# A change to a kernel

A Trainium2 kernel in raw Bass. Each change is traced through the code before it is run; then its result is given, and at the end why.

## The inputs

The reference program's inputs, by name, type and shape:

~~~text
x: float32 [64, 32, 128]
cond_1024: float32 [64, 128]
L0_cond_Wx: float32 [128, 128]
L0_cond_Wh: float32 [128, 128]
L0_cond_b: float32 [128]
L0_ffn_ws1: float32 [128, 128]
L0_ffn_bs1: float32 [128]
L0_ffn_ws2: float32 [128, 128]
L0_ffn_bs2: float32 [128]
L0_ffn_We1: float32 [31, 128, 128]
L0_ffn_Be1: float32 [31, 128]
L0_ffn_We2: float32 [31, 128, 128]
L0_ffn_Be2: float32 [31, 128]
L0_ffn_Wr: float32 [128, 31]
L0_ffn_br: float32 [31]
L1_cond_gate_w: float32 [384, 4]
L1_cond_gate_b: float32 [4]
L1_cond_time_w: float32 [128, 8]
L1_cond_time_b: float32 [8]
L1_cond_ew1: float32 [4, 128, 512]
L1_cond_eb1: float32 [4, 512]
L1_cond_ew2: float32 [4, 512, 128]
L1_cond_eb2: float32 [4, 128]
L1_cond_sw1: float32 [128, 512]
L1_cond_sb1: float32 [512]
L1_cond_sw2: float32 [512, 128]
L1_cond_sb2: float32 [128]
L1_ffn_gate_w: float32 [8, 128]
L1_ffn_w1: float32 [8, 128, 512]
L1_ffn_b1: float32 [8, 512]
L1_ffn_w2: float32 [8, 512, 128]
L1_ffn_b2: float32 [8, 128]
~~~

## The kernel

This version passes the check below. Parts that the changes do not touch are left out, as marked.

~~~python
from contextlib import ExitStack
import concourse.bass as bass
from concourse import mybir
ACT = mybir.ActivationFunctionType
ALU = mybir.AluOpType
AX = mybir.AxisListType.X
F32 = mybir.dt.float32
F32R = mybir.dt.float32r
B, T, D = 64, 32, 128
NT = B * T
P = 128
TILES = NT // P
C0 = 512
J0 = NT // C0
C1 = 1024
J1 = NT // C1
E0, K0 = 31, 3
N0 = E0 + 1
EC, KC = 4, 2
NC_ = EC + 1
EF, KF = 8, 2
FC = 4
GW = 32
T_HEAD = T_WRIST = T // 3
NEG = -3.0e38
TAKEN = 3.0e38
R_B0 = 0
R_BC = R_B0 + N0
R_BF = R_BC + NC_ * FC
R_YC = R_BF + EF * FC
R_YF = R_YC + NC_
R_GF = R_YF + EF
ROWS = R_GF + EF
F0, F1 = ([("F", j, f) for f in range(FC)] for j in range(2))
SLOTS = {("c", True): F0 + [("A", 0, 0)] + F1 + [("X", 0, 0)],
         ("c", False): F0 + F1,
         ("f", True): F0[:2] + [("R", 0, 0)] + F0[2:] + F1[:2] + [("X", 0, 0)] + F1[2:],
         ("f", False): F0 + F1}
ALL = ((0, C1), (0, C1))
SEES = [ALL, ALL, ((0, T_HEAD * B), ((T_HEAD + T_WRIST) * B - C1, C1)), ((T_HEAD * B, C1), (0, C1)), ALL]
LAG0 = 3
N_SMALL = 15
N_WC = 3 + EC
N_WF = 1 + EF
LAG1 = 2
def build(nc, x, cond, Wx, Wh, rb, ws1, bs1, ws2, bs2, We1, Be1, We2, Be2, Wr, br,
          cgw, cgb, ctw, ctb, ew1, eb1, ew2, eb2, sw1, sb1, sw2, sb2, fgw, fw1, fb1, fw2, fb2, out):
    ctx = ExitStack()
    with ctx:
        def sb(name, shape, dt):
            return ctx.enter_context(nc.sbuf_tensor(name, shape, dt))
        def sem(name):
            return ctx.enter_context(nc.semaphore(name))
        nat = sb("nat", [P, TILES, D], F32)
        c_f = sb("c_f", [P, NT], F32)
        x_f = sb("x_f", [P, NT], F32)
        h_f = sb("h_f", [P, NT], F32)
        in_hi = sb("in_hi", [P, NT], F32R)
        in_lo = sb("in_lo", [P, NT], F32R)
        raw1 = sb("raw1", [P, N0 * D], F32)
        raw2 = sb("raw2", [P, N0 * D], F32)
        rawc1 = sb("rawc1", [P, NC_ * FC * P], F32)
        rawc2 = sb("rawc2", [P, NC_ * FC * P], F32)
        w1h0 = sb("w1h0", [P, 2, D], F32R)
        w1l0 = sb("w1l0", [P, 2, D], F32R)
        w2h0 = sb("w2h0", [P, 2, D], F32R)
        w2l0 = sb("w2l0", [P, 2, D], F32R)
        w1h = sb("w1h", [P, FC * P], F32R)
        w1l = sb("w1l", [P, FC * P], F32R)
        w2h = sb("w2h", [P, FC * P], F32R)
        w2l = sb("w2l", [P, FC * P], F32R)
        hid = sb("hid", [P, 2, C1], F32)
        hid_hi = sb("hid_hi", [P, 4, C1], F32R)
        hid_lo = sb("hid_lo", [P, 4, C1], F32R)
        yg = sb("yg", [P, 2, C1], F32)
        gates_T = sb("gates_T", [GW, NT], F32)
        gb = sb("gb", [P, NT], F32)
        gates_f = sb("gates_f", [P, TILES, EF], F32)
        gates_fT = sb("gates_fT", [P, P], F32)
# ... lines 80 to 122 left out
        ps = ctx.enter_context(nc.psum_tensor("ps", [P, 8, 512], F32))
        bank = lambda n: ps[:, n, :]
        pair = lambda n: ps[:, n:n + 2, :].rearrange("p a b -> p (a b)")
        gt_d = nc.dram_tensor("gt_d", (GW, NT), F32, kind="Internal").ap()
        gf_d = nc.dram_tensor("gf_d", (EF, NT), F32, kind="Internal").ap()
# ... lines 128 to 162 left out
        s_gTp = sem("s_gTp")
        s_gT = sem("s_gT")
        s_v = sem("s_v")
        s_w1hi0 = sem("s_w1hi0")
        s_w1lo0 = sem("s_w1lo0")
        s_w2hi0 = sem("s_w2hi0")
        s_w2lo0 = sem("s_w2lo0")
        s_z0 = sem("s_z0")
        s_hid0 = sem("s_hid0")
        s_hg0 = sem("s_hg0")
        s_hi0 = sem("s_hi0")
        s_lo0 = sem("s_lo0")
        s_y0 = sem("s_y0")
        s_x1 = sem("s_x1")
        s_x1hi = sem("s_x1hi")
        s_x1lo = sem("s_x1lo")
        s_b0 = sem("s_b0")
        s_b = sem("s_b")
        s_wv = sem("s_wv")
        s_wp = sem("s_wp")
        s_full = sem("s_full")
        s_hid = sem("s_hid")
        s_free = sem("s_free")
        s_lo = sem("s_lo")
        s_y = sem("s_y")
        s_yg = sem("s_yg")
        s_acc = sem("s_acc")
        s_agg = sem("s_agg")
        s_gc = sem("s_gc")
        s_c = sem("s_c")
        s_chi = sem("s_chi")
        s_clo = sem("s_clo")
        s_fin = sem("s_fin")
        s_outp = sem("s_outp")
        s_nat = sem("s_nat")
        SLOTS_C = sum(len(SLOTS["c", e == 0]) for e in range(NC_))
        ITEMS_C = NC_ * 2 * FC
        N_ITEMS0 = N0 * J0
        G0 = (h_f, gb)
        GC = h_f
        block = ctx.enter_context(nc.Block())
        x_v = x.rearrange("b (i s) d -> s b i d", s=2)
        out_v = out.rearrange("b (i s) d -> s b i d", s=2)
        def slot_base(phase, e):
            if isinstance(e, int) and e == 0:
                return 0 if phase == "c" else SLOTS_C
            usual, first = len(SLOTS[phase, False]), len(SLOTS[phase, True])
            return e * usual + ((0 if phase == "c" else SLOTS_C) + first - usual)
        def item_base(phase, e):
            return e * (2 * FC) + (0 if phase == "c" else ITEMS_C)
        def yg_base(phase, e):
            return e * 2 + (0 if phase == "c" else 2 * NC_)
        def experts(eng, count, body):
            body(0, True, False)
            with eng.Fori(1, count - 1) as e:
                body(e, False, False)
            body(count - 1, False, True)
        def last_of(phase, e):
            return ("c", NC_ - 1) if phase == "f" and isinstance(e, int) and e == 0 else (phase, e - 1)
        def sees(phase, e, j):
            return SEES[e][j] if phase == "c" else (0, C1)
        def acc_base(phase, e):
            return e * 2 + (0 if phase == "c" else 2 * (NC_ - 1))
        @block.sync
        def _(sp):
            def quarter(q):
                for s in range(2):
                    sp.dma_start(nat[64 * s:64 * s + 64, 4 * q:4 * q + 4, :],
                                 x_v[s, :, 4 * q:4 * q + 4, :]).then_inc(s_x[q], 16)
            sp.dma_start(cond_n[:], cond).then_inc(s_rnnw, 16)
            quarter(0)
            sp.dma_start(wh[:], Wh).then_inc(s_rnnw, 16)
            sp.dma_start(wr[:], Wr).then_inc(s_rt, 16)
            sp.dma_start(br_b[:], br.partition_broadcast(P)).then_inc(s_rt, 16)
            for q in range(1, 4):
                quarter(q)
            small = [(rows[R_B0:R_B0 + 1, :], bs1.unsqueeze(0)), (rows[R_B0 + 1:R_BC, :], Be1),
# ... lines 240 to 247 left out
            assert len(small) == N_SMALL
            for dst, src in small:
                sp.dma_start(dst, src).then_inc(s_small, 16)
            for dst, routed, shared in ((raw1, We1, ws1), (raw2, We2, ws2)):
                d = dst[:].rearrange("p (e f) -> p e f", f=D)
# ... lines 253 to 261 left out
            for q in range(4):
                cut = slice(q * C0, (q + 1) * C0)
                sp.wait_ge(s_gT, q + 1)
                sp.dma_start(gt_d[:, cut], gates_T[:, cut]).then_inc(s_gd, 16)
                sp.wait_ge(s_gd, 16 * (q + 1))
                sp.dma_start(G0[1][:, cut], gt_d[0:1, cut].broadcast_to([P, C0])).then_inc(s_g1[q], 16)
            def gates0_of(i, first):
                for par in range(2):
                    if not first:
                        sp.wait_ge(s_hg0, i * (2 * J0) + (par - 2) * J0)
                    elif par:
                        sp.wait_ge(s_hg0, J0)
                    else:
                        sp.wait_ge(s_inhi, 4)
                        sp.wait_ge(s_lgp, 4)
                        sp.wait_ge(s_inlo, 4)
                        sp.wait_ge(s_res, 4)
                    sp.dma_start(G0[par][:], gt_d[bass.ds(i * 2 + (par - 1), 1), :].broadcast_to([P, NT])
                                 ).then_inc(s_g0[par], 16)
            gates0_of(1, True)
            with sp.Fori(2, N0 // 2) as i:
                gates0_of(i, False)
            sp.wait_ge(s_w1lo0, N0)
            sp.wait_ge(s_w2lo0, N0)
            sp.dma_start(raw1[:].rearrange("p (e f) -> p e f", e=EF),
                         fw1.rearrange("e k f -> k e f")).then_inc(s_wf, 16)
            d = raw2[:].rearrange("p (e c f) -> p e c f", e=EF, c=FC)
            for e in range(EF):
                sp.dma_start(d[:, e, :, :], fw2[e].rearrange("(c p) f -> p c f", p=P)).then_inc(s_wf, 16)
            sp.wait_ge(s_free, SLOTS_C + SLOTS["f", True].index(("X", 0, 0)) + 1)
            gf_v = gf_d.rearrange("e (i t) -> i e t", t=P)
            for i in range(TILES):
                sp.dma_start(gf_v[i], gates_fT[i * EF:(i + 1) * EF, :]).then_inc(s_gd, 16)
            sp.wait_ge(s_gd, 16 * (4 + TILES))
            def gates_of(e, first):
                for j in range(J1):
                    if not first:
                        sp.wait_ge(s_yg, yg_base("f", e - 1) + (j + 1))
                    cut = slice(j * C1, (j + 1) * C1)
                    sp.dma_start(GC[:, cut], gf_d[bass.ds(e, 1), cut].broadcast_to([P, C1])).then_inc(s_gf[j], 16)
            gates_of(0, True)
            with sp.Fori(1, EF) as e:
                gates_of(e, False)
            for j in range(J1):
                sp.wait_ge(s_nat, j + 1)
# ... lines 307 to 311 left out
        def _(pool):
# ... lines 313 to 322 left out
            def lo0(e, par, which):
                raw, hi, lo, s_hi, s_lo = ((raw1, w1h0, w1l0, s_w1hi0, s_w1lo0),
                                           (raw2, w2h0, w2l0, s_w2hi0, s_w2lo0))[which]
                pool.wait_ge(s_hi, e + 1)
                nc.gpsimd.tensor_tensor(lo[:, par, :], raw[:, bass.ds(e * D, D)], hi[:, par, :].bitcast(F32),
                                        ALU.subtract).then_inc(s_lo, 1)
            for q in range(4):
                cut = slice(q * C0, (q + 1) * C0)
                pool.wait_ge(s_inhi, q + 1)
                nc.gpsimd.tensor_tensor(in_lo[:, cut], h_f[:, cut], in_hi[:, cut].bitcast(F32),
# ... lines 333 to 337 left out
            for q in range(4):
                cut = slice(q * C0, (q + 1) * C0)
                pool.wait_ge(s_h, T)
                nc.gpsimd.tensor_tensor(x_f[:, cut], x_f[:, cut], h_f[:, cut], ALU.add).then_inc(s_res, 1)
# ... lines 342 to 348 left out
            def w_lo(half, e, raws, count):
                hi, lo, raw = ((w1h, w1l, raws[0]), (w2h, w2l, raws[1]))[half // 2]
                at = half % 2 * 2 * P
                pool.wait_ge(s_wv, count)
                nc.gpsimd.tensor_tensor(lo[:, at:at + 2 * P], raw[:, bass.ds(e * (FC * P) + at, 2 * P)],
                                        hi[:, at:at + 2 * P].bitcast(F32), ALU.subtract).then_inc(s_wp, 1)
            def add(phase, e, j):
                acc = c_f if phase == "c" else x_f
                lo, hi = sees(phase, e, j)
                cut = slice(j * C1 + lo, j * C1 + hi)
                pool.wait_ge(s_yg, yg_base(phase, e) + j + 1)
                nc.gpsimd.tensor_tensor(acc[:, cut], acc[:, cut], yg[:, j, lo:hi], ALU.add).then_inc(s_acc, 1)
            for half in range(4):
                w_lo(half, 0, (rawc1, rawc2), half + 1)
            def body(phase):
                raws = (rawc1, rawc2) if phase == "c" else (raw1, raw2)
                wbase = 0 if phase == "c" else 4 * NC_
                def one(e, first, last):
                    late = phase == "f" and first
                    if not (phase == "c" and first):
                        w_lo(3, e, raws, e * 4 + (wbase + 4))
                    if not first:
                        add(phase, e - 1, 1)
                    if not last and not late:
                        add(phase, e, 0)
                    if not last or phase == "c":
                        nxt, src = (0, (raw1, raw2)) if last else (e + 1, raws)
                        for half in range(3):
                            w_lo(half, nxt, src, e * 4 + (wbase + 4 + half + 1))
                    if late:
                        add(phase, e, 0)
                return one
            for e in range(NC_):
                body("c")(e, e == 0, e == NC_ - 1)
            experts(pool, EF, body("f"))
        @block.scalar
        def _(act):
            act.dma_start(wx[:], Wx).then_inc(s_rnnw, 16)
            act.dma_start(rb_c[:], rb.unsqueeze(1)).then_inc(s_rnnw, 16)
            act.wait_ge(s_cond, 2)
            nc.scalar.activation(silu_e[:], cond2[:], ACT.Exp, scale=-1.0).then_inc(s_silue, 1)
            def route_exp(q, cut, n, shifts):
                act.wait_ge(s_shift, shifts)
                nc.scalar.activation(ex[:, cut, 0:n], g_r1[:, cut, 0:n], ACT.Exp).then_inc(s_ex, 1)
            def w_hi0(par, cut, which):
                raw, hi, s = ((raw1, w1h0, s_w1hi0), (raw2, w2h0, s_w2hi0))[which]
                act.wait_ge(s_w0, 64)
                nc.scalar.activation(hi[:, par, :], raw[:, cut], ACT.Copy).then_inc(s, 1)
            act.wait_ge(s_rnnw, 64)
            for t in range(T):
                act.wait_ge(s_step, t + 1)
                nc.scalar.activation(h_f[:, t * B:(t + 1) * B], ps[:, t % 2, 0:B], ACT.Tanh,
                                     bias=rb_c[:, 0:1]).then_inc(s_h, 1)
                if t % 8 == 5 and t > 8:
                    q = t // 8 - 1
                    route_exp(q, slice(4 * q, 4 * q + 4), E0, q + 1)
                if t == T - 2:
                    w_hi0(0, slice(0, D), 0)
                    w_hi0(0, slice(0, D), 1)
            def item0(n, i, m, last):
                e_par, j = m // J0, m % J0
                act.wait_ge(s_z0, n + 1)
                if isinstance(n, int) and 2 <= n < J0 + 2:
                    act.wait_ge(s_lo0, n - 1)
                elif not (isinstance(n, int) and n < 2):
                    act.wait_ge(s_hg0, n - (J0 + 1))
                e = i * 2 + e_par
                if j == 0:
                    act.wait_ge(s_b0, e + 1)
                nc.scalar.activation(hid[:, m % 2, 0:C0], bank(4 + m % 4), ACT.Gelu,
                                     bias=bias0_cur[:, e_par:e_par + 1]).then_inc(s_hid0, 1)
                if isinstance(n, int) and n == 0:
                    route_exp(3, slice(12, 16), E0, 4)
                if not (isinstance(n, int) and n == 0):
                    hi0(n - 1, (m - 1) % 8)
                if j == 0 and not (isinstance(n, int) and n == 0):
                    w_hi0(e_par, bass.ds(e * D, D), 1)
                if j == 0 and not (last and e_par == 1):
                    w_hi0(1 - e_par, bass.ds(e * D + D, D), 0)
            def hi0(n, m):
                if isinstance(n, int) and n < J0:
                    act.wait_ge(s_hid0, n + 1)
                    src = hid
                else:
                    act.wait_ge(s_hg0, n - (J0 - 1))
                    src = yg
                if not (isinstance(n, int) and n < 4):
                    act.wait_ge(s_y0, n - 3)
                nc.scalar.activation(hid_hi[:, m % 4, 0:C0], src[:, m % 2, 0:C0], ACT.Copy).then_inc(s_hi0, 1)
            def pair0(i, first, last):
                for m in range(2 * J0):
                    item0(i * (2 * J0) + m, i, m, last)
            experts(act, N0 // 2, pair0)
            hi0(N_ITEMS0 - 1, 2 * J0 - 1)
            for q in range(4):
                cut = slice(q * C0, (q + 1) * C0)
                act.wait_ge(s_x1, q + 1)
                nc.scalar.activation(in_hi[:, cut], x_f[:, cut], ACT.Copy).then_inc(s_x1hi, 1)
            def c_hi(j):
                cut = slice(j * C1, (j + 1) * C1)
                act.wait_ge(s_c, j + 1)
                nc.scalar.activation(in_hi[:, cut], c_f[:, cut], ACT.Copy).then_inc(s_chi, 1)
            def body(phase):
                func = ACT.Gelu_apprx_tanh if phase == "c" else ACT.Relu
                def one(e, first, last):
                    n = 0
                    for k, (kind, j, f) in enumerate(SLOTS[phase, first]):
                        S = slot_base(phase, e) + k
                        lo, hi = sees(phase, e, j)
                        src = pair(4 + 2 * (k % 2))
                        act.wait_ge(s_full, S + 1)
                        if kind == "F":
                            item = item_base(phase, e) + n
                            bias = bias_cur[:, f:f + 1]
                            if j == 0 and f in (0, 2):
                                act.wait_ge(s_b, (e * 2 + (f // 2 + 1)) + (0 if phase == "c" else 2 * NC_))
                            if not (phase == "c" and first and n < 2):
                                act.wait_ge(s_lo, item - 1)
                            nc.scalar.activation(hid[:, n % 2, lo:hi], src[:, lo:hi], func,
                                                 bias=bias).then_inc(s_hid, 1)
                            if not (phase == "c" and first and n < 4):
                                act.wait_ge(s_y, item - 3)
                            nc.scalar.activation(hid_hi[:, n % 4, lo:hi], src[:, lo:hi], func,
                                                 bias=bias).then_inc(s_free, 1)
                            n += 1
                        elif kind == "A":
                            nc.scalar.activation(la[:], src[:, 0:EC], ACT.Copy).then_inc(s_free, 1)
                        elif kind == "R":
                            nc.scalar.activation(lgf[:, :, 0:EF],
                                                 src[:, 0:TILES * EF].rearrange("p (i e) -> p i e", e=EF),
                                                 ACT.Copy).then_inc(s_free, 1)
                        elif phase == "c":
                            nc.scalar.activation(gc_T[:].rearrange("p e b -> p (e b)"), src[:, 0:EC * B],
                                                 ACT.Copy).then_inc(s_free, 1)
                        else:
                            nc.scalar.activation(gates_fT[:], src[:, 0:P], ACT.Copy).then_inc(s_free, 1)
                        if phase == "c" and first and k == 6:
                            act.wait_ge(s_shift, 5)
                            nc.scalar.activation(ex[:, 0:1, 0:EC], g_r1[:, 0:1, 0:EC], ACT.Exp).then_inc(s_ex, 1)
                        if phase == "c" and last and k == 5:
# ... lines 489 to 491 left out
                        if phase == "f" and first and k == 5:
                            act.wait_ge(s_shift, 6)
                            nc.scalar.activation(ex[:, :, 0:EF], g_r1[:, :, 0:EF], ACT.Exp).then_inc(s_ex, 1)
                return one
            for e in range(NC_):
                body("c")(e, e == 0, e == NC_ - 1)
            experts(act, EF, body("f"))
            for j in range(J1):
                act.wait_ge(s_outp, j + 1)
                nc.scalar.activation(nat[:, 8 * j:8 * j + 8, :], pair(4 + 2 * j).rearrange("p (i d) -> p i d", d=D),
                                     ACT.Copy).then_inc(s_nat, 1)
        @block.vector
        def _(dve):
            chain = [0]
            def link(ins):
                chain[0] += 1
                ins.then_inc(s_v, 1)
                dve.wait_ge(s_v, chain[0])
            V = nc.vector
# ... lines 511 to 513 left out
            for q in range(4):
                dve.wait_ge(s_xp, q + 1)
                V.tensor_copy(x_f[:, q * C0:(q + 1) * C0], bank(4 + q % 2)).then_inc(s_xt, 1)
            dve.wait_ge(s_silue, 1)
            link(V.tensor_scalar(silu_e[:], silu_e[:], 1.0, None, ALU.add))
            link(V.reciprocal(silu_e[:], silu_e[:]))
            V.tensor_tensor(silu2[:], cond2[:], silu_e[:], ALU.mult).then_inc(s_silu, 1)
            def biases_and_modulation():
                dve.wait_ge(s_rowp, 1)
                V.tensor_copy(cols[:], ps[:, 6, 128:128 + ROWS]).then_inc(s_cols, 1)
                dve.wait_ge(s_small, 16 * N_SMALL)
                dve.wait_ge(s_modp, 1)
                V.tensor_tensor(mod[:], ps[:, 6, 256:256 + 2 * EC], ctb_b[:], ALU.add).then_inc(s_mod, 1)
                dve.wait_ge(s_mod, 1)
                V.tensor_scalar(mod[:, 0:EC], mod[:, 0:EC], 1.0, None, ALU.add).then_inc(s_mod, 1)
# ... lines 529 to 541 left out
            def shift(lg, tiles, n):
                cut = slice(tiles[0], tiles[-1] + 1)
                link(V.tensor_tensor(taken[:, cut, 0:n], left[:, cut, 0:n], lg[:, cut, 0:n], ALU.not_equal))
                V.tensor_tensor(g_r1[:, cut, 0:n], lg[:, cut, 0:n],
                                top8[:, cut, 0:1].broadcast_to([P, len(tiles), n]),
                                ALU.subtract).then_inc(s_shift, 1)
            def softmax(tiles, n, exs, out_g):
                cut = slice(tiles[0], tiles[-1] + 1)
                dve.wait_ge(s_ex, exs)
                link(V.tensor_reduce(ssum[:, cut], ex[:, cut, 0:n], AX, ALU.add))
                link(V.reciprocal(rsum[:, cut], ssum[:, cut]))
                link(V.tensor_tensor(ex[:, cut, 0:n], ex[:, cut, 0:n], taken[:, cut, 0:n], ALU.mult))
                V.tensor_tensor(out_g, ex[:, cut, 0:n],
                                rsum[:, cut].unsqueeze(2).broadcast_to([P, len(tiles), n]),
                                ALU.mult).then_inc(s_gates, 1)
            def gates_T_out(q):
                dve.wait_ge(s_gTp, q + 1)
                V.tensor_copy(gates_T[:, q * C0:(q + 1) * C0], ps[0:GW, 7, :]).then_inc(s_gT, 1)
            def w_hi(half, e, raws):
                hi, raw = ((w1h, raws[0]), (w2h, raws[1]))[half // 2]
                at = half % 2 * 2 * P
                V.tensor_copy(hi[:, at:at + 2 * P], raw[:, bass.ds(e * (FC * P) + at, 2 * P)]).then_inc(s_wv, 1)
# ... lines 564 to 567 left out
                    V.tensor_tensor(lg0[:, 4 * q:4 * q + 4, 0:E0],
                                    ps[:, 2, 128 * q:128 * q + 128].rearrange("p (i e) -> p i e", e=GW)[:, :, 0:E0],
                                    br_b[:].unsqueeze(1).broadcast_to([P, 4, E0]), ALU.add).then_inc(s_lg, 1)
                    dve.wait_ge(s_lg, q + 1)
                    topk(lg0, tiles, E0, K0, take8, 0, 0)
                    topk(lg0, tiles, E0, K0, take8, 1, E0 + 9)
                    shift(lg0, tiles, E0)
                else:
                    softmax(tiles, E0, q + 1, gates[:, 4 * q:4 * q + 4, 0:E0])
            dve.wait_ge(s_const, 8)
            for q in range(4):
                dve.wait_ge(s_h, 8 * q + 8)
                cut = slice(q * C0, (q + 1) * C0)
                V.tensor_copy(in_hi[:, cut], h_f[:, cut]).then_inc(s_inhi, 1)
                route0(q, 0)
                if q < 3:
                    route0(q, 1)
                    gates_T_out(q)
                if q == 1:
                    biases_and_modulation()
                if q == 2:
                    dve.wait_ge(s_wc, 16 * N_WC)
                    for half in range(4):
                        w_hi(half, 0, (rawc1, rawc2))
            def bias0(e, par):
                V.tensor_scalar(bias0_cur[:, par:par + 1], cols[:, bass.ds(e + R_B0, 1)], 0.0, None,
                                ALU.add).then_inc(s_b0, 1)
            def bias1(phase, e, half):
                at = e * FC + ((R_BC if phase == "c" else R_BF) + 2 * half)
                V.tensor_scalar(bias_cur[:, 2 * half:2 * half + 2], cols[:, bass.ds(at, 2)], 0.0, None,
                                ALU.add).then_inc(s_b, 1)
            def hg0(n, i, m):
                j = m % J0
                dve.wait_ge(s_hid0, n + 1)
                if isinstance(n, int) and n < 2 * J0:
                    dve.wait_ge(s_g1[j], 16)
                elif j == 0:
                    dve.wait_ge(s_g0[m // J0], i * 16)
                dve.wait_ge(s_lo0, n - 1)
                V.tensor_tensor(yg[:, m % 2, 0:C0], hid[:, m % 2, 0:C0], G0[m // J0][:, j * C0:(j + 1) * C0],
                                ALU.mult).then_inc(s_hg0, 1)
            def lo0(n, m):
                dve.wait_ge(s_hi0, n + 1)
                src = hid if isinstance(n, int) and n < J0 else yg
                V.tensor_tensor(hid_lo[:, m % 4, 0:C0], src[:, m % 2, 0:C0], hid_hi[:, m % 4, 0:C0].bitcast(F32),
                                ALU.subtract).then_inc(s_lo0, 1)
            def pair0(i, first, last):
                for m in range(2 * J0):
                    n = i * (2 * J0) + m
                    if first and m == 6:
                        gates_T_out(3)
                    if not (first and m < J0):
                        hg0(n, i, m)
                    if not (first and m == 0):
                        lo0(n - 1, (m - 1) % 8)
                    if first and m == 1:
                        route0(3, 1)
                    if m % J0 == 0 and not (last and m == J0):
                        bias0(i * 2 + (m // J0 + 1), 1 - m // J0)
            bias0(0, 0)
            bias1("c", 0, 0)
            bias1("c", 0, 1)
            experts(dve, N0 // 2, pair0)
            lo0(N_ITEMS0 - 1, 2 * J0 - 1)
            def x1_lo(q):
                cut = slice(q * C0, (q + 1) * C0)
                dve.wait_ge(s_x1hi, q + 1)
                V.tensor_tensor(in_lo[:, cut], x_f[:, cut], in_hi[:, cut].bitcast(F32), ALU.subtract).then_inc(s_x1lo, 1)
            for q in range(4):
                cut = slice(q * C0, (q + 1) * C0)
                dve.wait_ge(s_res, q + 1)
                dve.wait_ge(s_y0, N_ITEMS0 - J0 + q + 1)
                V.tensor_tensor(x_f[:, cut], x_f[:, cut], bank(q), ALU.add).then_inc(s_x1, 1)
                if q:
                    x1_lo(q - 1)
            x1_lo(3)
            def means(part):
                seg = x_f[:].rearrange("p (t b) -> p b t", b=B)
                cuts = (slice(0, T_HEAD), slice(T_HEAD, T_HEAD + T_WRIST), slice(T_HEAD + T_WRIST, T))
                if part < 3:
                    if part == 0:
                        dve.wait_ge(s_x1, 4)
                    V.tensor_reduce(agg_s[:, part, :], seg[:, :, cuts[part]], AX, ALU.add).then_inc(s_v, 1)
# ... lines 651 to 660 left out
            def gate_c(part):
                if part == 0:
# ... lines 663 to 669 left out
                    shift(lgc, [0], EC)
                elif part == 1:
                    softmax([0], EC, 5, wbe[:].unsqueeze(1))
                    dve.wait_ge(s_gates, 5)
# ... lines 674 to 678 left out
            def route_f(part):
                tiles = list(range(TILES))
                if part == 0:
                    dve.wait_ge(s_free, SLOTS_C + 3)
                    topk(lgf, tiles, EF, KF, take8f, 0, 0)
                elif part == 1:
                    topk(lgf, tiles, EF, KF, take8f, 1, 16)
                    shift(lgf, tiles, EF)
                else:
                    softmax(tiles, EF, 6, gates_f[:])
            def evac(phase, e, j):
# ... lines 690 to 692 left out
                if phase == "c" and e == 0:
                    V.tensor_scalar(yg[:, j, lo:hi], pair(2 * j)[:, lo:hi], bias, None, ALU.add).then_inc(s_yg, 1)
                    return
                if phase == "f" and isinstance(e, int) and e == 0:
                    dve.wait_ge(s_c, 2)
                else:
                    dve.wait_ge(s_acc, acc_base(phase, e) + (j - 1))
                if phase == "c":
                    dve.wait_ge(s_free, len(SLOTS["c", True]))
                    n = (hi - lo) // B
                    V.scalar_tensor_tensor(yg[:, j, lo:hi].rearrange("p (t b) -> p t b", b=B),
                                           pair(2 * j)[:, lo:hi].rearrange("p (t b) -> p t b", b=B), bias,
                                           gc_T[:, e - 1, :].unsqueeze(1).broadcast_to([P, n, B]),
                                           ALU.add, ALU.mult).then_inc(s_yg, 1)
                    return
                dve.wait_ge(s_gf[j], e * 16 + 16)
                V.scalar_tensor_tensor(yg[:, j, :], pair(2 * j), bias, GC[:, j * C1:(j + 1) * C1],
                                       ALU.add, ALU.mult).then_inc(s_yg, 1)
            def total(phase, j):
                count = NC_ if phase == "c" else EF
                acc, s = (c_f, s_c) if phase == "c" else (x_f, s_fin)
                cut = slice(j * C1, (j + 1) * C1)
                dve.wait_ge(s_yg, yg_base(phase, count - 1) + j + 1)
                dve.wait_ge(s_acc, acc_base(phase, count - 1) + (j - 1))
                V.tensor_tensor(acc[:, cut], acc[:, cut], yg[:, j, :], ALU.add).then_inc(s, 1)
            def c_lo(j):
                cut = slice(j * C1, (j + 1) * C1)
                dve.wait_ge(s_chi, j + 1)
                V.tensor_tensor(in_lo[:, cut], c_f[:, cut], in_hi[:, cut].bitcast(F32), ALU.subtract).then_inc(s_clo, 1)
            def body(phase):
                raws = (rawc1, rawc2) if phase == "c" else (raw1, raw2)
                def one(e, first, last):
                    base = slot_base(phase, e)
                    late = phase == "f" and first
                    nxt, src = (0, (raw1, raw2)) if last else (e + 1, raws)
                    prefetch = not (last and phase == "f")
                    n = 0
                    for k, (kind, j, f) in enumerate(SLOTS[phase, first]):
# ... lines 731 to 733 left out
                        dve.wait_ge(s_free, base + (k + 1))
                        V.tensor_tensor(hid_lo[:, n % 4, lo:hi], hid[:, n % 2, lo:hi],
                                        hid_hi[:, n % 4, lo:hi].bitcast(F32), ALU.subtract).then_inc(s_lo, 1)
                        n += 1
                        if (j, f) == (0, 0) and not (phase == "c" and first):
                            dve.wait_ge(s_y, item_base(phase, e))
                            w_hi(3, e, raws)
# ... lines 741 to 754 left out
                        if (j, f) == (1, 0):
                            if not late:
                                evac(phase, e, 0)
                            if last:
# ... lines 759 to 761 left out
                        if (j, f) == (1, 1):
                            if prefetch and last:
                                dve.wait_ge(s_wf, 16 * N_WF)
                            if prefetch:
                                w_hi(0, nxt, src)
                                bias1("f" if last else phase, nxt, 0)
                            if phase == "c" and first:
# ... lines 769 to 771 left out
                        if (j, f) == (1, 3) and prefetch:
                            w_hi(1, nxt, src)
                            bias1("f" if last else phase, nxt, 1)
                            dve.wait_ge(s_y, item_base(phase, e) + (4 + 2))
                            w_hi(2, nxt, src)
                    if late:
                        evac(phase, e, 0)
# ... lines 779 to 786 left out
        def _(pe):
            M = nc.tensor
            def mm3(o, wts, src, start=True, stop=True):
                (wa, wb), (va, vb) = wts, src
                M.matmul(o, wa, va, start=start, stop=False, skip_group_check=True)
                M.matmul(o, wa, vb, start=False, stop=False, skip_group_check=True)
                return M.matmul(o, wb, va, start=False, stop=stop, skip_group_check=True)
            def x_tiles(q):
                pe.wait_ge(s_x[q], 32)
                if q >= 2:
                    pe.wait_ge(s_xt, q - 1)
                for k in range(4):
                    last = M.transpose(ps[:, 4 + q % 2, k * P:(k + 1) * P], nat[:, 4 * q + k, :], ident[:])
                last.then_inc(s_xp, 1)
# ... lines 801 to 804 left out
            def x_part(t):
                if t % 8 == 0:
                    pe.wait_ge(s_xt, t // 8 + 1)
                M.matmul(ps[:, t % 2, 0:B], wx[:], x_f[:, t * B:(t + 1) * B], start=True, stop=False)
            def logits(q):
                if q:
                    pe.wait_ge(s_lg, q)
                else:
                    pe.wait_ge(s_rt, 32)
                for i in range(4 * q, 4 * q + 4):
                    last = M.matmul(ps[:, 2, i * GW:i * GW + E0], h_f[:, i * P:(i + 1) * P], wr[:], start=True, stop=True)
                last.then_inc(s_lgp, 1)
            def gates_turn(q):
                pe.wait_ge(s_gates, q + 1)
                if q:
                    pe.wait_ge(s_gT, q)
                for k in range(4):
                    last = M.transpose(ps[0:GW, 7, k * P:(k + 1) * P], gates[:, 4 * q + k, :], ident[:])
                last.then_inc(s_gTp, 1)
            x_part(0)
            for t in range(T):
# ... lines 826 to 828 left out
                else:
                    pe.wait_ge(s_h, t)
                    prev = h_f[:, (t - 1) * B:t * B]
                M.matmul(ps[:, t % 2, 0:B], wh[:], prev, start=False, stop=True).then_inc(s_step, 1)
                if t + 1 < T:
                    x_part(t + 1)
                if t in (1, 2, 3):
                    x_tiles(t)
                if t == 18:
                    pe.wait_ge(s_small, 16 * N_SMALL)
                    M.transpose(ps[:, 6, 128:128 + ROWS], rows[:], ident[0:ROWS, 0:ROWS]).then_inc(s_rowp, 1)
                if t == 19:
                    pe.wait_ge(s_silu, 1)
                    M.matmul(ps[:, 6, 256:256 + 2 * EC], silu2[:].rearrange("p a b -> p (a b)"), ctw_s[:],
                             start=True, stop=True).then_inc(s_modp, 1)
                if t % 8 == 0 and t:
                    logits(t // 8 - 1)
                if t % 8 == 7 and t > 8:
                    gates_turn(t // 8 - 1)
            pe.wait_ge(s_h, T)
            logits(3)
            def item0(n, i, m, first):
                e_par, j = m // J0, m % J0
                cut = slice(j * C0, (j + 1) * C0)
                e = i * 2 + e_par
                if j == 0:
                    pe.wait_ge(s_w1lo0, e + 1)
                if first and e_par == 0:
                    pe.wait_ge(s_inlo, j + 1)
                if first and m == 2:
                    pe.wait_ge(s_mod, 1)
                if first and m == 3:
                    pe.wait_ge(s_gT, 3)
                if first and m == 2 * J0 - 1:
                    pe.wait_ge(s_gT, 4)
                if not (first and m < 4):
                    pe.wait_ge(s_hid0, n - 3)
                mm3(bank(4 + m % 4), (w1h0[:, e_par, :], w1l0[:, e_par, :]),
                    (in_hi[:, cut], in_lo[:, cut])).then_inc(s_z0, 1)
                if first and m == 5:
                    pe.wait_ge(s_hid0, 4)
                    gates_turn(3)
            def second0(n, m, first, last):
                e_par, j = m // J0, m % J0
                cut = slice(j * C0, (j + 1) * C0)
                if first and m == 2:
                    pe.wait_ge(s_lg, 4)
                if last and e_par == 0:
                    M.matmul(bank(j), be2[:], gates_T[:, cut], start=False, stop=False, skip_group_check=True)
                pe.wait_ge(s_lo0, n + 1)
                mm3(bank(j), (w2h0[:, e_par, :], w2l0[:, e_par, :]),
                    (hid_hi[:, m % 4, 0:C0], hid_lo[:, m % 4, 0:C0]),
                    start=first and e_par == 0, stop=last and e_par == 1).then_inc(s_y0, 1)
            def pair0(i, first, last):
                for m in range(2 * J0):
                    item0(i * (2 * J0) + m, i, m, first)
                    if not (first and m < LAG0):
                        b = m - LAG0
                        w = b % (2 * J0)
                        if w % J0 == 0:
                            pe.wait_ge(s_w2lo0, i * 2 + (w // J0 + 1))
                        second0(i * (2 * J0) + b, w, first and b >= 0, last and b >= 0)
            experts(pe, N0 // 2, pair0)
            for n in range(N_ITEMS0 - LAG0, N_ITEMS0):
                second0(n, n % (2 * J0), False, True)
            def by_bank(lo, hi):
                return [(h, max(lo, 512 * h), min(hi, 512 * (h + 1))) for h in range(2)
                        if max(lo, 512 * h) < min(hi, 512 * (h + 1))]
            def second(phase, e, n, j, f):
                item = item_base(phase, e) + n
                wbase = 0 if phase == "c" else 4 * NC_
                if j == 0 and f in (0, 2):
                    pe.wait_ge(s_wp, e * 4 + (wbase + 3 + f // 2))
                if f == 0 and not (phase == "c" and e == 0):
                    pe.wait_ge(s_yg, yg_base(phase, e) + (j - 1))
                pe.wait_ge(s_lo, item + 1)
                cut = slice(f * P, (f + 1) * P)
                for h, lo, hi in by_bank(*sees(phase, e, j)):
                    last = mm3(bank(2 * j + h)[:, lo - 512 * h:hi - 512 * h], (w2h[:, cut], w2l[:, cut]),
                               (hid_hi[:, n % 4, lo:hi], hid_lo[:, n % 4, lo:hi]), start=f == 0, stop=f == FC - 1)
                last.then_inc(s_y, 1)
            def body(phase):
                def one(e, first, last):
                    slots = SLOTS[phase, first]
                    wbase = 0 if phase == "c" else 4 * NC_
                    before = last_of(phase, e)
                    ahead = SLOTS[before[0], phase == "c" and not first and e == 1][-LAG1:]
                    line = ahead + slots
                    n_of = [2 * FC - sum(s[0] == "F" for s in ahead[k:]) for k in range(LAG1)]
                    n_of += [sum(s[0] == "F" for s in slots[:k]) for k in range(len(slots))]
                    for k, (kind, j, f) in enumerate(slots):
                        S = slot_base(phase, e) + k
                        b0 = 4 + 2 * (k % 2)
                        if not (phase == "c" and first and k < 2):
                            pe.wait_ge(s_free, S - 1)
                        if kind == "F":
                            if j == 0 and f in (0, 2):
                                pe.wait_ge(s_wp, e * 4 + (wbase + 1 + f // 2))
                            if phase == "f" and first and f == 0:
                                pe.wait_ge(s_clo, j + 1)
                            cut = slice(f * P, (f + 1) * P)
                            for h, lo, hi in by_bank(*sees(phase, e, j)):
                                if phase == "c" and first and f == 0:
                                    pe.wait_ge(s_x1lo, 2 * j + h + 1)
                                s = slice(j * C1 + lo, j * C1 + hi)
                                op = mm3(bank(b0 + h)[:, lo - 512 * h:hi - 512 * h], (w1h[:, cut], w1l[:, cut]),
                                         (in_hi[:, s], in_lo[:, s]))
                        elif kind == "A":
                            pe.wait_ge(s_agg, 3)
                            for q in range(3):
                                op = M.matmul(ps[:, b0, 0:EC], agg[:, q, :, :].rearrange("p a b -> p (a b)"),
                                              cgw_s[:, q, :], start=q == 0, stop=q == 2)
                        elif kind == "R":
                            pe.wait_ge(s_c, 2)
                            for i in range(TILES):
                                op = M.matmul(ps[:, b0, i * EF:(i + 1) * EF], c_f[:, i * P:(i + 1) * P],
                                              cols[:, R_GF:R_GF + EF], start=True, stop=True)
                        elif phase == "c":
                            pe.wait_ge(s_gc, 1)
                            for q in range(EC):
                                op = M.matmul(ps[:, b0, q * B:(q + 1) * B], gc_w[:, q, :], ident[0:B, 0:B],
                                              start=True, stop=True)
                        else:
                            pe.wait_ge(s_gates, 6)
                            op = M.transpose(ps[:, b0, 0:P], gates_f[:].rearrange("p i e -> p (i e)"), ident[:])
                        op.then_inc(s_full, 1)
                        kind, j, f = line[k]
                        if kind == "F" and not (phase == "c" and first and k < LAG1):
                            second(*(before if k < LAG1 else (phase, e)), n_of[k], j, f)
                return one
# ... lines 959 to 970 left out
_INS = ['x', 'cond_1024', 'L0_cond_Wx', 'L0_cond_Wh', 'L0_cond_b', 'L0_ffn_ws1', 'L0_ffn_bs1', 'L0_ffn_ws2',
# ... lines 972 to 975 left out
def kernel(**inputs):
# ... lines 977 to 979 left out
    from concourse.bass_utils import run_bass_kernel_spmd as _run
    nc = _bacc.Bacc("TRN2", target_bir_lowering=False, num_devices=1)
    arrays, args = {}, []
    for name in _INS:
        a = _np.ascontiguousarray(inputs[name])
        arrays[f"in_{name}_dram"] = a
        args.append(nc.dram_tensor(f"in_{name}_dram", a.shape, _mybir.dt.from_np(a.dtype), kind="ExternalInput").ap())
    args.append(nc.dram_tensor("out_0_dram", (B, T, D), F32, kind="ExternalOutput").ap())
# ... lines 988 to 991 left out
~~~

## The check

Each version is built for the chip and then run in the instruction-level simulator with its race detector on. The run must end, and the outputs must be finite and agree with the reference within bounds. A version can fail by a data race, a semaphore race, a deadlock, NaN or inf, wrong values, a read of memory that it has not written, or a refusal by the build. The simulator fills memory that was never written with NaN and refuses most reads of bytes that still belong to an earlier tile.

## Change 1, to the kernel above

~~~diff
--- before.py
+++ after.py
@@ -38,7 +38,7 @@
          ("f", False): F0 + F1}
 ALL = ((0, C1), (0, C1))
 SEES = [ALL, ALL, ((0, T_HEAD * B), ((T_HEAD + T_WRIST) * B - C1, C1)), ((T_HEAD * B, C1), (0, C1)), ALL]
-LAG0 = 3
+LAG0 = 4
 N_SMALL = 15
 N_WC = 3 + EC
 N_WF = 1 + EF
@@ -198,6 +198,8 @@
         SLOTS_C = sum(len(SLOTS["c", e == 0]) for e in range(NC_))
         ITEMS_C = NC_ * 2 * FC
         N_ITEMS0 = N0 * J0
+        hid0, yg0 = (t[:].rearrange("p a (b c) -> p (a b) c", c=C0) for t in (hid, yg))
+        hid_hi0, hid_lo0 = (t[:].rearrange("p a (b c) -> p (a b) c", c=C0) for t in (hid_hi, hid_lo))
         G0 = (h_f, gb)
         GC = h_f
         block = ctx.enter_context(nc.Block())
@@ -408,33 +410,35 @@
             def item0(n, i, m, last):
                 e_par, j = m // J0, m % J0
                 act.wait_ge(s_z0, n + 1)
-                if isinstance(n, int) and 2 <= n < J0 + 2:
-                    act.wait_ge(s_lo0, n - 1)
-                elif not (isinstance(n, int) and n < 2):
-                    act.wait_ge(s_hg0, n - (J0 + 1))
+                if isinstance(n, int) and 4 <= n < J0 + 4:
+                    act.wait_ge(s_lo0, n - 3)
+                elif not (isinstance(n, int) and n < 4):
+                    act.wait_ge(s_hg0, n - (J0 + 3))
                 e = i * 2 + e_par
                 if j == 0:
                     act.wait_ge(s_b0, e + 1)
-                nc.scalar.activation(hid[:, m % 2, 0:C0], bank(4 + m % 4), ACT.Gelu,
+                nc.scalar.activation(hid0[:, m % 4, :], bank(4 + m % 4), ACT.Gelu,
                                      bias=bias0_cur[:, e_par:e_par + 1]).then_inc(s_hid0, 1)
                 if isinstance(n, int) and n == 0:
                     route_exp(3, slice(12, 16), E0, 4)
                 if not (isinstance(n, int) and n == 0):
                     hi0(n - 1, (m - 1) % 8)
                 if j == 0 and not (isinstance(n, int) and n == 0):
+                    if not (isinstance(n, int) and n == J0):
+                        act.wait_ge(s_y0, n - J0)
                     w_hi0(e_par, bass.ds(e * D, D), 1)
                 if j == 0 and not (last and e_par == 1):
                     w_hi0(1 - e_par, bass.ds(e * D + D, D), 0)
             def hi0(n, m):
                 if isinstance(n, int) and n < J0:
                     act.wait_ge(s_hid0, n + 1)
-                    src = hid
+                    src = hid0
                 else:
                     act.wait_ge(s_hg0, n - (J0 - 1))
-                    src = yg
-                if not (isinstance(n, int) and n < 4):
-                    act.wait_ge(s_y0, n - 3)
-                nc.scalar.activation(hid_hi[:, m % 4, 0:C0], src[:, m % 2, 0:C0], ACT.Copy).then_inc(s_hi0, 1)
+                    src = yg0
+                if not (isinstance(n, int) and n < 8):
+                    act.wait_ge(s_y0, n - 7)
+                nc.scalar.activation(hid_hi0[:, m % 8, :], src[:, m % 4, :], ACT.Copy).then_inc(s_hi0, 1)
             def pair0(i, first, last):
                 for m in range(2 * J0):
                     item0(i * (2 * J0) + m, i, m, last)
@@ -603,13 +607,14 @@
                     dve.wait_ge(s_g1[j], 16)
                 elif j == 0:
                     dve.wait_ge(s_g0[m // J0], i * 16)
-                dve.wait_ge(s_lo0, n - 1)
-                V.tensor_tensor(yg[:, m % 2, 0:C0], hid[:, m % 2, 0:C0], G0[m // J0][:, j * C0:(j + 1) * C0],
+                if not (isinstance(n, int) and n < J0 + 4):
+                    dve.wait_ge(s_lo0, n - 3)
+                V.tensor_tensor(yg0[:, m % 4, :], hid0[:, m % 4, :], G0[m // J0][:, j * C0:(j + 1) * C0],
                                 ALU.mult).then_inc(s_hg0, 1)
             def lo0(n, m):
                 dve.wait_ge(s_hi0, n + 1)
-                src = hid if isinstance(n, int) and n < J0 else yg
-                V.tensor_tensor(hid_lo[:, m % 4, 0:C0], src[:, m % 2, 0:C0], hid_hi[:, m % 4, 0:C0].bitcast(F32),
+                src = hid0 if isinstance(n, int) and n < J0 else yg0
+                V.tensor_tensor(hid_lo0[:, m % 8, :], src[:, m % 4, :], hid_hi0[:, m % 8, :].bitcast(F32),
                                 ALU.subtract).then_inc(s_lo0, 1)
             def pair0(i, first, last):
                 for m in range(2 * J0):
@@ -877,7 +882,7 @@
                     M.matmul(bank(j), be2[:], gates_T[:, cut], start=False, stop=False, skip_group_check=True)
                 pe.wait_ge(s_lo0, n + 1)
                 mm3(bank(j), (w2h0[:, e_par, :], w2l0[:, e_par, :]),
-                    (hid_hi[:, m % 4, 0:C0], hid_lo[:, m % 4, 0:C0]),
+                    (hid_hi0[:, m % 8, :], hid_lo0[:, m % 8, :]),
                     start=first and e_par == 0, stop=last and e_par == 1).then_inc(s_y0, 1)
             def pair0(i, first, last):
                 for m in range(2 * J0):
~~~

### Trace

1. The hunks, in order.
 - `LAG0` goes 3 to 4. It is used in PE `pair0` (`m < LAG0`, `b = m - LAG0`) and in PE's tail loop.
 - New views are `hid0`, `yg0` ([P,4,512]) and `hid_hi0`, `hid_lo0` ([P,8,512]).
 - ACT `item0`: its waits on `s_lo0`/`s_hg0` move, its output goes to `hid0[m % 4]`, and a new `s_y0` wait precedes the w2h0 write.
 - ACT `hi0`: sources have 4 slots, the destination 8, and the `s_y0` wait is n-7.
 - DVE `hg0` and `lo0`: the same slots, and the wait is now `s_lo0 >= n-3`, skipped for n < 8.
 - PE `second0`: operands are read from slot `m % 8`.

2. Views. `hid` is [P,2,1024] F32, so "p a (b c) -> p (a b) c" with c=512 gives 4 contiguous slots; `hid_hi` is [P,4,1024] and gives 8. No bytes are added. Slots are `m % 4` and `m % 8` with m in 0..7, and n = 8i+m, so the slot equals n mod 4 or n mod 8. The matmul operand is still F32R, 512 columns. These are legal.

3. Reuse of hid0. Does ACT item n overwrite item n-4 while it is still read?
 - For n=4..7 it waits `s_lo0 >= n-3`. At n=4 that is 1, so lo0(0) has finished, and hi0(0) preceded it through `s_hi0`. Items 0..3 have no hg0.
 - For n=8 it waits `s_hg0 >= 1`. The first hg0 is n=4, so item 4 has been read; hi0(4) and lo0(4) read `yg0`.
 - A middle trip n=20 waits `s_hg0 >= 13`. Count 13 is hg0(16), the occupant of slot 0. This closes.

4. Reuse of yg0. Slots 0..3 are first written by hg0(4..7), unguarded by the new `if`, and nothing in this phase used them before. hg0(8) waits `s_lo0 >= 5`, so lo0(4) has finished, and it had waited for hi0(4). This closes.

5. Reuse of hid_hi0 and hid_lo0. hi0(8) waits `s_y0 >= 1`, so second0(0), the reader of slot 0, is complete. lo0(8) waits `s_hi0 >= 9`, which follows that. Both closed.

6. w2h0. With the looser hi0 wait, does ACT overwrite w2h0[par] too early? At n=8 (expert 2, par 0) the new line waits `s_y0 >= 4`, so second0(0..3) of expert 0 are complete. PE issues second0(3) after item0(7) at m=7, before item0(8), so it can be met. At n=4 the wait is skipped; w2h0[1] has no earlier reader. Pool's w2l0 write comes after `s_w2hi0`, hence after the same point.

7. First PE pair, i=0.
 - m=0..3 issues item0(0..3), no second0.
 - m=4: item0(4) waits `s_hid0 >= 1`. Then b=0, w=0, `w % J0 == 0`, and the wait is `s_w2lo0 >= 0*2 + 1` = 1. Expert 0's w2 halves come from ACT at t = T-2, so it is met. second0(0) waits `s_lo0 >= 1`; lo0(0) follows hi0(0), which ACT issues in item0(1). This is met.
 - m=5: item0(5), then `gates_turn(3)` waits `s_hid0 >= 4` and `s_gates` 4; the second wait is fed by `route0(3, 1)` at DVE m=1 (its body is partly left out).
 - m=7: item0(7) waits `s_gT` 4. DVE gives it at m=6, after lo0(4), which needs hi0(4) from ACT item0(5) and hg0(4). None of them needs item 7. second0(3) follows.
 The first pair gets through.

8. Second PE pair, i=1, m=0 (the first trip of the Fori). item0(8) waits `s_w1lo0 >= 3` and `s_hid0 >= 5`, and is issued. Then b = 0-4 = -4, and `w = b % (2 * J0)` = 4. Now `w % J0 == 0` holds at negative b. With lag 3, b ran -3..4, so w=4 came only at m=7 with b=4, in the same pair as i. The line waits `s_w2lo0 >= i*2 + (w // J0 + 1)` = 2+2 = 4. The item due is n=4, of expert 1, needing only count 2. Can count 4 come?

9. Who gives count 4? Pool `lo0(e, par, 1)` adds one to `s_w2lo0` after `s_w2hi0 >= e+1`, so count 4 needs `s_w2hi0 >= 4`. ACT's increments of `s_w2hi0` are expert 0 at t = T-2, then `w_hi0(e_par, ..., 1)` in item0 when j==0: n=4 (2), n=8 (3), n=12 (4). The fourth lies in ACT item0(12), behind `act.wait_ge(s_z0, 13)`. PE gives 13 only with item0(12), which stands at m=4 of pair i=1, behind the wait of step 8 on the same PE stream. After item0(8), `s_z0` is 9 and stays there.

10. Could another unit raise it? `sp.wait_ge(s_w2lo0, N0)` expects 32 for 32 experts, so one increment per expert; Pool's calling lines are left out, but the printed `pool.wait_ge(s_hi, e + 1)` before each fourth subtraction caps it. ACT processes item 8 at most, then stops at `s_z0 >= 10`. DVE stops for item 9 at `s_hid0`. SP waits on `s_hg0` for later gates. Every engine stops, so the cycle is PE to Pool to ACT to PE.

11. Tail. `for n in range(N_ITEMS0 - LAG0, N_ITEMS0)` now covers 124..127, all of expert 31, with no wait of its own on `s_w2lo0`. The only PE wait reaching 32 would be the misplaced one of step 8 in the last pair. It lies beyond the stall, so it adds nothing that is met first.

12. Weighing. Slot reuse closes by the moved waits, and w2h0 by the new `s_y0` wait. No race appears in the first nine items on the printed lines. The wait at i=1, m=0 asks for the low half of expert 3 before PE has issued items 9 to 12, on every schedule. The forecast is a hang early in the second expert pair.

Verdict before the run: it deadlocks (chance of passing: 2 in 100).

### Result

The version deadlocked.

~~~text
DeadlockException: Deadlock detected!
simulate(): machine quiescent with 5 timeline(s) still parked — deadlock:
  Core 0: ACT waits for PE, PE waits for PL, PL waits for ACT.
  The program has branches, so an instruction said to be still to come may never run.
  Core 0: ACT is stuck at I-596 (RegisterAlu, just before kernel.py:420): s_z0 (Sem150) is 9 and must be >= 10. PE I-2192 (Matmult, kernel.py:798) adds 1 on each pass of its loop, and PE is stuck in that loop at I-2196; 15 more instructions would add to it.
  Core 0: PE is stuck at I-2196 (EventSemaphore, just before kernel.py:796): s_w2lo0 (Sem149) is 3 and must be >= 4. PL I-266 (TensorTensor, kernel.py:329) adds 1 on each pass of its loop, and PL is stuck in that loop at I-282; 1 more instruction would add to it.
  Core 0: PL is stuck at I-282 (RegisterAlu, just before kernel.py:329): s_w2hi0 (Sem148) is 3 and must be >= 4. ACT I-583 (Activation, kernel.py:398) adds 1 on each pass of its loop, and ACT is stuck in that loop at I-596; 3 more instructions would add to it.
  Core 0: SP is stuck at I-3403 (FusedRegOps, just before kernel.py:281): s_hg0 (Sem152) is 5 and must be >= 8. DVE I-1345 (TensorTensor, kernel.py:612) adds 1 on each pass of its loop, and DVE is stuck in that loop at I-1361; 15 more instructions would add to it.
  Core 0: DVE is stuck at I-1361 (RegisterAlu, just before kernel.py:612): s_hid0 (Sem151) is 9 and must be >= 10. ACT I-567 (Activation, kernel.py:420) adds 1 on each pass of its loop, and ACT is stuck in that loop at I-596; 15 more instructions would add to it.
~~~

## Trying a fix

Step 8 found it: PE waits for `s_w2lo0` 4 at 3, closing the ring through PL (`s_w2hi0` 3) and ACT (`s_z0` 9). Count from `b // J0`, giving 2. Expert 31 now falls entirely to the tail (step 11), which needs its own wait for `N0`.

~~~diff
--- before.py
+++ after.py
@@ -892,7 +892,8 @@
                         w = b % (2 * J0)
                         if w % J0 == 0:
-                            pe.wait_ge(s_w2lo0, i * 2 + (w // J0 + 1))
+                            pe.wait_ge(s_w2lo0, i * 2 + (b // J0 + 1))
                         second0(i * (2 * J0) + b, w, first and b >= 0, last and b >= 0)
             experts(pe, N0 // 2, pair0)
+            pe.wait_ge(s_w2lo0, N0)
             for n in range(N_ITEMS0 - LAG0, N_ITEMS0):
                 second0(n, n % (2 * J0), False, True)
~~~

At b = -4 the wait becomes `i * 2`, exactly the experts through the one due; at b = 0 it stays `i * 2 + 1`. The tail waits for 32, whose producer is ACT at item 124, after `s_y0` 120, already issued by PE. No buffer or semaphore is added. The remaining risk is a slot-reuse race beyond item 8 that the stall hid, though the counts for `hid0`, `yg0`, `hid_hi0` and `w2h0` close on the printed lines. Chance of passing: 91 in 100.

The patched version passed the check.

The pass confirms the pair of edits; neither was run alone, nor was the patched version run on a chip. It cures the fault without excess order, gives up nothing of the change, and shows no slot-reuse race. In the forecast, "whose producer is ACT at item 124" is inexact: ACT writes the high half there, and Pool's `lo0` then raises `s_w2lo0` to 32. The wait could also stand inside `second0`.

## Why change 1 failed

The rule comes from the code: the wait before an item's second matmul must count through that item's own expert, in the loop and in the tail. At lag 3 the negative b gave w 5 to 7, where no wait stands, and m=7 waited for the odd expert in its own pair. A chip would hang too (not run): the Trainium skill's page on debugging hangs lists unsatisfiable waits as a usual cause.

The trace in hindsight. The trace's forecast was right, and by the real cause. Step 8 decided it: "= 2+2 = 4. The item due is n=4, of expert 1". Steps 9 and 10 closed the cycle, and the message bears them out. SP's need of 8 is 2\*8-2\*4, and its `s_hg0` of 5 counts items 4 to 8.

One detail is loose: step 7 says that expert 0's w2 halves come from ACT, but ACT writes only the high half, and the `s_w2lo0` count comes from Pool's `lo0`; its conclusion stands. Step 11's missing wait in the tail did no harm by itself: the misplaced wait in the last pair (i=15, m=0) asks for 32 and stands ahead of the tail. Once that wait is corrected the tail needs its own, and the patched version has one there.

Steps 7 and 10 leaned on the left-out body of `route0` and on Pool's left-out calling lines; the message shows Pool parked as said. The slot reuse of steps 3 to 6 is supported by the patched version's pass in the simulator.

To carry over. When a software pipeline's lag changes, recompute every wrapped index that feeds a wait count for the trips where the lagged index is negative, and check that the count belongs to the item being consumed and not to the current loop pair. Then check that the items moved into the tail still have their waits.
